# A change to a kernel

A Trainium2 kernel in raw Bass. Each change is traced through the code before it is run; then its result is given, and at the end why.

## The inputs

From the reference program:

~~~python
kernel_name = 'mk_seq_postln_d1_jaxref_r4_1a40e1'
_drawn_inputs = setup_inputs
def setup_inputs(seed: int=0):
    np.random.seed(seed)
    _w = jnp.asarray
    def _L0_attn_setup():
        import jax, jax.numpy as jnp
        import numpy as np
        import math
        B, N, E, D = (4, 2048, 256, 64)
        key = jax.random.key(seed)
        kx, kq, kk, kv, ko = jax.random.split(key, 5)
        x = jax.random.normal(kx, (B, N, E), dtype=jnp.float32)
        wq = jnp.sign(jax.random.normal(kq, (D, E), dtype=jnp.float32)) / math.sqrt(E)
        wk = jnp.sign(jax.random.normal(kk, (D, E), dtype=jnp.float32)) / math.sqrt(E)
        wv = jnp.sign(jax.random.normal(kv, (D, E), dtype=jnp.float32)) / math.sqrt(E)
        wo = jnp.sign(jax.random.normal(ko, (E, D), dtype=jnp.float32)) / math.sqrt(D)
        return {'x': x, 'wq': wq, 'wk': wk, 'wv': wv, 'wo': wo}
    _L0_attn_in = _L0_attn_setup()
    def _L0_ffn_setup():
        import jax, jax.numpy as jnp
        import numpy as np
        D_IN, D_HID = (256, 1024)
        def _ternary(key, shape):
            return jax.random.randint(key, shape, -1, 2).astype(jnp.float32)
        def _tlin(x, w, s):
            return jnp.einsum('bsi,oi->bso', x, w) * s
        key = jax.random.key(seed)
        ks = jax.random.split(key, 12)
        inv = lambda fan: 1.0 / np.sqrt(fan).astype(np.float32)
        return {'x': jax.random.normal(ks[0], (4, 512, D_IN), dtype=jnp.float32), 'w1_w': _ternary(ks[1], (D_HID, D_IN)), 'w1_s': jax.random.uniform(ks[2], (D_HID,), dtype=jnp.float32) * inv(D_IN), 'w2_w': _ternary(ks[3], (D_HID, D_IN)), 'w2_s': jax.random.uniform(ks[4], (D_HID,), dtype=jnp.float32) * inv(D_IN), 'h1_w': _ternary(ks[5], (D_HID, D_HID)), 'h1_s': jax.random.uniform(ks[6], (D_HID,), dtype=jnp.float32) * inv(D_HID), 'h2_w': _ternary(ks[7], (D_HID, D_HID)), 'h2_s': jax.random.uniform(ks[8], (D_HID,), dtype=jnp.float32) * inv(D_HID), 'w3_w': _ternary(ks[9], (D_IN, D_HID)), 'w3_s': jax.random.uniform(ks[10], (D_IN,), dtype=jnp.float32) * inv(D_HID)}
    _L0_ffn_in = _L0_ffn_setup()
    _d = {'L0_attn_x': _L0_attn_in['x'], 'L0_attn_wq': _L0_attn_in['wq'], 'L0_attn_wk': _L0_attn_in['wk'], 'L0_attn_wv': _L0_attn_in['wv'], 'L0_attn_wo': _L0_attn_in['wo'], 'L0_ffn_w1_w': _L0_ffn_in['w1_w'], 'L0_ffn_w1_s': _L0_ffn_in['w1_s'], 'L0_ffn_w2_w': _L0_ffn_in['w2_w'], 'L0_ffn_w2_s': _L0_ffn_in['w2_s'], 'L0_ffn_h1_w': _L0_ffn_in['h1_w'], 'L0_ffn_h1_s': _L0_ffn_in['h1_s'], 'L0_ffn_h2_w': _L0_ffn_in['h2_w'], 'L0_ffn_h2_s': _L0_ffn_in['h2_s'], 'L0_ffn_w3_w': _L0_ffn_in['w3_w'], 'L0_ffn_w3_s': _L0_ffn_in['w3_s']}
    _x0 = _d['L0_attn_x']
    _d['L0_attn_x'] = jax.random.normal(jax.random.fold_in(jax.random.key(seed), 1), (1, 4096, 256), dtype=_x0.dtype)
    del _x0
    return _d
def setup_inputs(seed=0):
    import zlib
    import numpy as np
    out = dict(_drawn_inputs(seed))
    spreads = {}
    factors = {'L0_ffn_w1_w': 8.0,
     'L0_ffn_w1_s': 8.0,
     'L0_ffn_w2_w': 8.0,
     'L0_ffn_w2_s': 8.0,
     'L0_ffn_h1_w': 8.0,
     'L0_ffn_h1_s': 8.0,
     'L0_ffn_h2_w': 8.0,
     'L0_ffn_h2_s': 8.0,
     'L0_ffn_w3_w': 8.0,
     'L0_ffn_w3_s': 8.0}
    for name, (base, spread) in spreads.items():
        noise = np.random.default_rng([zlib.crc32(name.encode()), seed]).standard_normal(out[name].shape)
        drawn = base * np.exp(spread * noise) if base else spread * noise
        out[name] = jnp.asarray(drawn.astype(out[name].dtype))
    for name, factor in factors.items():
        out[name] = (out[name] * factor).astype(out[name].dtype)
    return out
~~~

## The kernel

This version passes the check below. Parts that the changes do not touch are left out, as marked.

~~~python
import math
import concourse.bass as bass
from concourse import mybir
from contextlib import ExitStack
P = 128
TOK, E, D, HID = 4096, 256, 64, 1024
BLK = 512
NB = TOK // BLK
NP = NB // 2
TPB = BLK // P
EC = E // P
HC = HID // P
HALF = HID // 2
KH = HC // 2
EPS = 1e-5
CTX_SCALE = math.sqrt(3.0 / D)
NCST = 4
WCH = 1024
W1_AT, W2_AT = 0, EC * HID
FRONT = [*range(2, NB), 0, 1]
NPROD = 7
USES = 18
# ... lines 23 to 31 stand in the diff
WARM_START, WARM_TR, WARM_L1 = 7, 3, 4
TR1_AFTER = 5
def quarters(p):
    return (0, 1, 2, 3, 4, 5) if p % 2 == 0 else (1, 0, 3, 2, 5, 4)
def homes(p, l):
    a, b, c, d, e, f = quarters(p)
    return (a, b, c, d, e, f) if l == 0 else (f, e, b, a, c, d)
def slot_of(p, u):
    return (u - 2 if p == NP - 1 and u >= 16 else u) % SLOTS
def operand_home(p, u):
    if u < 2 * NPROD:
        x11, x21, x12, x22, t2, _ = homes(p, u // NPROD)
        return (x11, x21, t2, x11, x21, x12, x22)[u % NPROD]
    x11, x21, _, _, t2, c11 = homes(p, 1)
    return (c11, t2, x11, x21)[u - 2 * NPROD]
def build(nc, xT_in, xr_in, wkv_src, wq_in, wo_in, w1_in, w2_in, h1_in, h2_in, w3_src, sc_in, s3_in, out):
    f32, f32r, i32, u16 = mybir.dt.float32, mybir.dt.float32r, mybir.dt.int32, mybir.dt.uint16
    ALU, ACT, AX = mybir.AluOpType, mybir.ActivationFunctionType, mybir.AxisListType
    ctx = ExitStack()
    with ctx:
# ... lines 52 to 63 left out
        w12 = sb("w12", [P, 2 * EC * HID], f32r)
        w3_at = top[0]
        w3 = sb("w3", [P, HC, E], f32r)
# ... lines 67 to 72 left out
        R = [sb(f"R{i}", [P, 2, KH, BLK], f32r) for i in range(SLOTS)]
# ... lines 74 to 105 left out
        unit = [over(f"unit{i}", unit_at[i], [P, 4, HALF]) for i in range(NU)]
        beside = [over(f"beside{i}", beside_at[i], [P, HALF]) for i in range(NU)]
        scaled = U[:, 1, 2:4, :].rearrange("p a n -> p (a n)").rearrange("p (t e) -> p t e", e=E)
        ps = ctx.enter_context(nc.psum_tensor("ps", [P, 8, BLK], f32))
# ... lines 110 to 119 left out
        unit_in = [sem(f"unit_in{i}") for i in range(NU)]
        unit_out = [sem(f"unit_out{i}") for i in range(NU)]
# ... lines 122 to 124 left out
        combo_step, combos_made, bits_done = sem("combo_step"), sem("combos_made"), sem("bits_done")
        flagsum, fsum_done, flag_done = sem("flagsum"), sem("fsum_done"), sem("flag_done")
# ... lines 127 to 129 left out
        q_ready, qhi_done, qlo_done = sem("q_ready"), sem("qhi_done"), sem("qlo_done")
# ... lines 131 to 134 left out
        prod, cp_done, add_done, gelu_done = sem("prod"), sem("cp_done"), sem("add_done"), sem("gelu_done")
        w3a, w3c, w3b, w3_used = sem("w3a"), sem("w3c"), sem("w3b"), sem("w3_used")
        sum_done = [sem(f"sum_done{i}") for i in range(2)]
# ... lines 138 to 141 left out
        norm_done = [sem(f"norm_done{i}") for i in range(2)]
# ... lines 143 to 164 left out
        def n_gelu(L, i, j):
            return 16 * L + 4 * i + j + 1
# ... lines 167 to 187 left out
        def _(sp):
# ... lines 189 to 196 left out
            def load_w12(i):
                at = i * EC * HID
                sp.wait_ge(w12_relayed[i], 16)
                sp.dma_start(w12[:, at:at + EC * HID].bitcast(f32), w12_dram[:, at:at + EC * HID]).then_inc(w12_in[i], 16)
# ... lines 201 to 204 left out
            def load_unit(i):
                if i >= 6:
                    sp.wait_ge(l1_tile, 2 * HC * (i - 5))
                src = sources[i // KH].rearrange("p (h i n) -> p h i n", h=2, i=KH)[:, :, i % KH, :]
                sp.dma_start(unit[i][:, :, :].rearrange("p (h a) n -> p h (a n)", h=2), src).then_inc(unit_in[i], 16)
            def store_unit(i):
                sp.wait_ge(combos_made, i + 1)
                sp.dma_start(combos[:, i // KH, 0:4, i % KH, :], unit[i][:, :, :]).then_inc(unit_out[i], 16)
                sp.dma_start(combos[:, i // KH, 4, i % KH, :], beside[i][:, :]).then_inc(unit_out[i], 16)
# ... lines 214 to 223 left out
            def store_block(b):
                sp.wait_ge(norm_done[1], b + 1)
# ... lines 226 to 234 left out
            load_unit(0)
            sp.wait_ge(kv_ready, 1)
            load_x(FRONT[4], 0)
            sp.wait_ge(kv_ready, 2)
            load_x(FRONT[5], 1)
            load_unit(1)
            sp.wait_ge(kv_ready, 3)
            load_x(FRONT[6], 2)
            sp.wait_ge(kv_ready, 4)
            load_x(FRONT[7], 3)
            relay_w12(0)
            relay_w12(1)
            sp.wait_ge(kv_ready, 5)
            load_rows(0)
            load_unit(2)
            load_w12(0)
            sp.wait_ge(kv_ready, 6)
            load_rows(1)
            load_w12(1)
# ... lines 254 to 272 stand in the diff
            for p in range(NP):
                g = 2 * NPROD * p
                load_ring(g + 3)
                if p > 0:
                    store_block(2 * p - 2)
                load_ring(g + 4)
                if p > 0:
                    store_block(2 * p - 1)
                    if p < NP - 1:
                        sp.wait_ge(stored[0], 16 * p)
                        load_x(2 * p + 2, (2 * p + 2) % 4)
                load_ring(g + 5)
# ... lines 285 to 299 stand in the diff
                        sp.wait_ge(unit_out[5], UNIT_STORED)
                        sp.wait_ge(bits_done, n_bits("sums", 5))
                        sp.dma_start(w3[:, :, :].rearrange("p k e -> p (k e)").bitcast(f32), w3_dram).then_inc(w3_in, 16)
            store_block(NB - 2)
            for q in range(TPB):
                sp.wait_ge(tile_norm[1], q + 1)
                at = (NB - 1) * TPB * E + q * E
                sp.dma_start(out[:, at:at + E], xr[:, 3, q * E:(q + 1) * E]).then_inc(stored[1], 16)
            sp.wait_ge(stored[0], NP * 16)
            sp.wait_ge(stored[1], (NP - 1 + TPB) * 16)
        @block.gpsimd
        def _(pool):
            nc.gpsimd.memset(ident[:, :], 0.0).then_inc(made, 1)
            pool.wait_ge(made, 1)
            nc.gpsimd.affine_select(out=ident[:, :], in_=ident[:, :], compare_op=ALU.not_equal, fill=1.0, base=0,
                                    pattern=[[-1, P]], channel_multiplier=1).then_inc(made, 1)
            nc.gpsimd.memset(ones[:, :], 1.0).then_inc(made, 1)
            nc.gpsimd.memset(nhalf[:, :], -0.5).then_inc(made, 1)
# ... lines 318 to 320 left out
            def combine(i):
                w11, w21, w12_, w22 = (unit[i][:, a, :] for a in range(4))
                pool.wait_ge(unit_in[i], 16)
                pool.wait_ge(bits_done, n_bits("whole", i))
                if i in (4, 5):
                    pool.wait_ge(op_ready, 2)
                if i >= 6:
                    pool.wait_ge(h_made, 2 * HC)
                nc.gpsimd.tensor_tensor(beside[i][:, :], w11, w21, ALU.subtract).then_inc(combo_step, 1)
                pool.wait_ge(combo_step, 3 * i + 1)
                nc.gpsimd.tensor_tensor(w21, w21, w22, ALU.add).then_inc(combo_step, 1)
                pool.wait_ge(combo_step, 3 * i + 2)
                nc.gpsimd.tensor_tensor(w11, w21, w11, ALU.subtract).then_inc(combo_step, 1)
                pool.wait_ge(combo_step, 3 * i + 3)
                nc.gpsimd.tensor_tensor(w12_, w12_, w11, ALU.subtract).then_inc(combos_made, 1)
            def inverse_deviation(ln, n):
                k = (n - ln) % 2
                pool.wait_ge(aggr_done[ln], n)
                nc.gpsimd.tensor_tensor(ve[ln][:, k, :], mv[ln][:, k, :, 1], eps[:, :], ALU.add).then_inc(ve_done[ln], 1)
                pool.wait_ge(ve_done[ln], n)
                nc.gpsimd.tensor_tensor(rstd[ln][:, k, :], ve[ln][:, k, :], nhalf[:, :], ALU.pow).then_inc(rstd_done[ln], 1)
            def inverse_deviation_tilewise(ln):
                for q in range(TPB):
                    pool.wait_ge(tile_aggr[ln], q + 1)
                    nc.gpsimd.tensor_tensor(ve[ln][:, ln, q:q + 1], mv[ln][:, ln, q, 1:2], eps[:, 0:1], ALU.add).then_inc(tile_ve[ln], 1)
                    pool.wait_ge(tile_ve[ln], q + 1)
                    nc.gpsimd.tensor_tensor(rstd[ln][:, ln, q:q + 1], ve[ln][:, ln, q:q + 1], nhalf[:, 0:1], ALU.pow).then_inc(tile_rstd[ln], 1)
            def quarter_made(p, l, which, c):
                if l == 0:
                    pool.wait_ge(h_made, HC * (2 * p + which // 2) + KH * (which % 2) + c + 1)
                else:
                    pool.wait_ge(gelu_done, n_gelu(2 * p, (0, 1, 3, 2)[which], c))
            def differences(p, l):
                L = 2 * p + l
                x11, _, x12, x22, t2 = (quarter[i] for i in homes(p, l)[:5])
                for c in range(KH):
# ... lines 357 to 360 left out
                    pool.wait_ge(t_done, n_t(L, 2 * c))
                    if l == 1:
                        pool.wait_ge(lo_done, n_split(p, 5, c))
                    elif p > 0:
                        pool.wait_ge(lo_done, n_split(p - 1, 16, c))
                    else:
                        pool.wait_ge(unit_out[0], UNIT_STORED)
                        pool.wait_ge(bits_done, n_bits("sums", 0))
                    nc.gpsimd.tensor_tensor(t2[:, c, :], x22[:, c, :], x12[:, c, :], ALU.subtract).then_inc(t_done, 1)
            def further_differences(p, l):
                L, u0 = 2 * p + l, NPROD * l
                x11, x21, _, _, t2 = (quarter[i] for i in homes(p, l)[:5])
                for c in range(KH):
                    pool.wait_ge(lo_done, n_split(p, u0, c))
                    pool.wait_ge(t_done, n_t(L, 2 * c + 1))
                    nc.gpsimd.tensor_tensor(x11[:, c, :], t2[:, c, :], x11[:, c, :], ALU.subtract).then_inc(t_done, 1)
                for c in range(KH):
# ... lines 378 to 398 stand in the diff
                    inverse_deviation(0, 2 * p + 3)
                further_differences(p, 1)
                inverse_deviation(1, 2 * p + 1)
            inverse_deviation_tilewise(1)
        @block.scalar
        def _(act):
            taken = [0]
            def bits(src, s, col):
                if taken[0]:
                    act.wait_ge(bits_done, taken[0])
                taken[0] += 1
                nc.scalar.activation(junk[:, 0:src.shape[1]], src, ACT.Copy, accum_out=lowf[:, s, col:col + 1]).then_inc(bits_done, 1)
            def bits_of_w12(i):
                act.wait_ge(w12_in[i // EC], 16)
                bits(low_halves(w12[:, i * WCH:(i + 1) * WCH]), 0, i)
            def bits_of_whole(i):
                act.wait_ge(unit_in[i], 16)
                bits(low_halves(unit[i][:, :, :].rearrange("p a n -> p (a n)")), 1 + i // KH, 3 * (i % KH))
            def bits_of_sums(i):
                act.wait_ge(combos_made, i + 1)
                bits(low_halves(unit[i][:, 0:3, :].rearrange("p a n -> p (a n)")), 1 + i // KH, 3 * (i % KH) + 1)
                bits(low_halves(beside[i][:, :]), 1 + i // KH, 3 * (i % KH) + 2)
            def bits_of_w3(h):
                act.wait_ge(w3_in, 16)
                bits(low_halves(w3[:, h * KH:(h + 1) * KH, :].rearrange("p k e -> p (k e)")), 3, h)
            def hi_of_q(b, bank):
                act.wait_ge(q_ready, b + 1)
                if b >= 2:
# ... lines 427 to 432 stand in the diff
                if b in (2, 3):
                    act.wait_ge(unit_out[b + 4], UNIT_STORED)
                for c in range(EC):
                    nc.scalar.copy(x1T[b % 2][:, 0, c, :], ps[:, bank + c, :]).then_inc(trhi_done, 1)
            def silu(beta, j, base):
                act.wait_ge(l1_tile, 2 * HC * beta + 2 * j + 1)
                if beta > 0 or j >= 2:
                    act.wait_ge(h_made, HC * beta + j - 1)
                if beta == 2 and j == 0:
                    act.wait_ge(unit_out[6], UNIT_STORED)
                    act.wait_ge(unit_out[7], UNIT_STORED)
                nc.scalar.activation(sg[:, j % 2, :], ps[:, base + (2 * j) % 4, :], ACT.Silu, scale=sc[:, 0, j:j + 1]).then_inc(silu_done, 1)
            def slot_free(p, u):
                if p == NP - 1 and u >= 16:
                    act.wait_ge(w3a, NP)
                    return
                p, u = (p, u - SLOTS) if u >= SLOTS else (p - 1, u + USES - SLOTS)
# ... lines 450 to 461 left out
            def hi(p, u, c):
                L, n = 2 * p + u // NPROD, u % NPROD
                if u >= 2 * NPROD:
                    act.wait_ge(gelu_done, n_gelu(2 * p + 1, u - 2 * NPROD, c))
# ... lines 466 to 470 left out
                else:
                    act.wait_ge(gelu_done, n_gelu(2 * p, {0: 0, 1: 1, 6: 2}[n], c))
                slot_free(p, u)
                nc.scalar.copy(R[slot_of(p, u)][:, 0, c, :], quarter[operand_home(p, u)][:, c, :]).then_inc(hi_done, 1)
            def copy_out(L, i, j):
                act.wait_ge(prod, n_prod(L, (0, 2, 3)[i], j))
                if i == 1:
                    act.wait_ge(gelu_done, n_gelu(L, 0, j))
                elif L > 0:
                    act.wait_ge(gelu_done, n_gelu(L - 1, 3 if i == 0 else 2, j))
# ... lines 481 to 484 left out
                if i == 2 and L % 2 == 0 and L > 0:
                    act.wait_ge(sum_done[1], L)
                nc.scalar.copy(U[:, 1 if i == 2 else 0, j, :], ps[:, B + j, :]).then_inc(cp_done, 1)
            def gelu(p, l, i, j):
# ... lines 489 to 501 left out
                elif i == 1:
                    act.wait_ge(prod, n_prod(L, 4, j))
                    src, dst = ps[:, B + j, :], t2
                    act.wait_ge(lo_done, n_split(p, u0 + 2, j))
                    act.wait_ge(t_done, n_t(L, 15))
                elif i == 2:
                    act.wait_ge(add_done, n_add(L, 1, j))
                    src, dst = U[:, 1, j, :], x11
                    act.wait_ge(lo_done, n_split(p, u0 + 3, j))
                else:
                    act.wait_ge(add_done, n_add(L, 2, j))
                    src, dst = U[:, 0, j, :], x21
                    act.wait_ge(lo_done, n_split(p, u0 + 4, j))
                nc.scalar.activation(quarter[dst][:, j, :], src, ACT.Gelu, scale=sc[:, 2 + l, chunk:chunk + 1]).then_inc(gelu_done, 1)
            def hidden(p, l):
                L, u0 = 2 * p + l, NPROD * l
                more = p < NP - 1
                for j in range(KH):
# ... lines 520 to 541 stand in the diff
                            hi_of_q(2 * p + 2 + i, A + i)
                        else:
                            hi_of_transposed(2 * p + 2 + i, A + 2 * i)
# ... lines 545 to 558 stand in the diff
                    for c in range(KH):
                        hi(p, u0 + 9, c)
                for j in range(KH):
                    gelu(p, l, 3, j)
                    if l == 0:
                        hi(p, u0 + 8, j)
                    elif not more:
                        hi(p, u0 + 10, j)
            act.wait_ge(made, 6)
            nc.scalar.activation(rstd[1][:, 0, 0:1], ones[:, :], ACT.Silu)
            bits_of_whole(0)
            bits_of_sums(0)
            bits_of_whole(1)
# ... lines 572 to 600 stand in the diff
                if p < NP - 1:
                    beta = 2 * p + 2
                    for j in range(HC):
                        silu(beta, j, B)
                        hi(p, 15 + j // KH, j % KH)
                    for j in range(HC):
                        silu(beta + 1, j, B)
                        if j < KH:
                            hi(p, 17, j)
                        else:
                            hi(p + 1, 0, j - KH)
                    for c in range(KH):
                        hi(p + 1, 1, c)
        @block.vector
        def _(dve):
            def flag_out(s):
                dve.wait_ge(flagsum, s + 1)
                nc.vector.tensor_reduce(fsum[:, s:s + 1], flag_at(s), AX.X, ALU.max).then_inc(fsum_done, 1)
                dve.wait_ge(fsum_done, s + 1)
                nc.vector.tensor_scalar(flag[:, s:s + 1], fsum[:, s:s + 1], 0.0, None, ALU.is_gt).then_inc(flag_done, 1)
# ... lines 621 to 630 left out
            def residual1(b, bank):
                dve.wait_ge(op_ready, b + 1)
                dve.wait_ge(xf_in[b % 4], xf_rows(b))
                nc.vector.tensor_tensor(xr[:, b % 4, :], ps[:, bank:bank + 2, :].rearrange("p a n -> p (a n)"),
                                        xr[:, b % 4, :], ALU.add).then_inc(sum_done[0], 1)
            def residual2(b):
                if b % 2 == 0:
                    dve.wait_ge(w3a, b // 2 + 1)
                else:
                    dve.wait_ge(w3b, b // 2 + 1)
                nc.vector.tensor_tensor(scaled, rows_of(b), s3b[:, :].unsqueeze(1).broadcast_to([P, TPB, E]),
                                        ALU.mult).then_inc(w3_used, 1)
                dve.wait_ge(w3_used, b + 1)
                nc.vector.tensor_tensor(xr[:, b % 4, :], scaled.rearrange("p t e -> p (t e)"), xr[:, b % 4, :],
                                        ALU.add).then_inc(sum_done[1], 1)
            def stats(ln, b, n):
                y = xr[:, b % 4, :].rearrange("p (t e) -> p t e", e=E)
                dve.wait_ge(sum_done[ln], n)
                if n > 2:
                    dve.wait_ge(norm_done[ln], n - 2)
                elif b == 2:
                    dve.wait_ge(tile_norm[0], TPB)
                for q in range(TPB):
                    last = nc.vector.bn_stats(st[ln][:, b % 2, q, :], y[:, q, :])
                last.then_inc(stats_done[ln], 1)
                dve.wait_ge(stats_done[ln], n)
# ... lines 657 to 670 stand in the diff
                dve.wait_ge(silu_done, HC * beta + j + 1)
                dve.wait_ge(l1_tile, 2 * HC * beta + 2 * j + 2)
                nc.vector.scalar_tensor_tensor(quarter[dst][:, j % KH, :], ps[:, base + (2 * j + 1) % 4, :], sc[:, 1, j:j + 1],
                                               sg[:, j % 2, :], ALU.mult, ALU.mult).then_inc(h_made, 1)
            def lo(p, u, c):
                r = R[slot_of(p, u)]
                if p == 0 and u < 2:
                    chunks = KH * u + c + 1
                    dve.wait_ge(h_made, chunks)
                    nc.vector.tensor_copy(r[:, 0, c, :], quarter[operand_home(p, u)][:, c, :]).then_inc(hi_early, 1)
                    dve.wait_ge(hi_early, chunks)
                else:
                    dve.wait_ge(hi_done, n_hi(p, u, c))
                nc.vector.tensor_tensor(r[:, 1, c, :], quarter[operand_home(p, u)][:, c, :], r[:, 0, c, :].bitcast(f32),
                                        ALU.subtract).then_inc(lo_done, 1)
            def add_first(L, j):
                dve.wait_ge(cp_done, n_copy(L, 0, j))
                dve.wait_ge(prod, n_prod(L, 1, j))
# ... lines 689 to 697 left out
            def hidden(p, l):
# ... lines 699 to 701 left out
                if l == 0 and p > 0:
                    residual2(2 * p - 1)
                    stats(1, 2 * p - 1, 2 * p)
# ... lines 705 to 711 left out
                if l == 0 and p > 0:
                    normalise(1, 2 * p - 1, 2 * p)
                if l == 1 and more:
                    normalise(0, a, a)
                for j in range(KH):
                    lo(p, u0 + 4, j)
                if l == 1 and more:
                    normalise(0, b, b)
                for j in range(KH):
                    lo(p, u0 + 5, j)
                if more:
                    for i in range(2):
                        if l == 0:
                            lo_of_q(a + i, A + i)
                        else:
                            lo_of_transposed(a + i, A + 2 * i)
                for j in range(KH):
                    lo(p, u0 + 6, j)
                for j in range(KH + 1):
                    if j < KH:
                        add_fourth(L, j)
                    if j > 0:
# ... lines 734 to 741 stand in the diff
                if l == 1 and not more:
                    for c in range(KH):
                        lo(p, u0 + 8, c)
# ... lines 745 to 750 stand in the diff
                        lo(p, u0 + 8, j - 1)
                    if j > 0 and l == 1 and not more:
                        lo(p, u0 + 10, j - 1)
                if l == 0 and more:
                    stats(0, a, a)
                    stats(0, b, b)
            nc.vector.memset(zeros[:, :], 0.0).then_inc(zeros_made, 1)
            for f in range(NB):
                dve.wait_ge(kv_ready, f + 1)
                if f >= 2:
                    dve.wait_ge(et_ready, f - 1)
                nc.vector.tensor_copy(kv[f % 2][:, :], ps[:, f % 2, :]).then_inc(kv_out, 1)
            dve.wait_ge(et_ready, NB)
            nc.vector.tensor_copy(ET[:, :, :], ps[0:D, 2, 0:D].unsqueeze(1).broadcast_to([D, 2, D])).then_inc(et_out, 1)
            dve.wait_ge(t1_ready, 1)
            nc.vector.tensor_scalar(T1[:, :], ps[:, 3, 0:E], CTX_SCALE, None, ALU.mult).then_inc(t1_out, 1)
            dve.wait_ge(t1_out, 1)
            nc.vector.tensor_copy(T1s[:, 0, :], T1[:, :]).then_inc(t1_split, 1)
# ... lines 769 to 771 left out
            def normalised_tilewise(ln, b, add, early):
                y = xr[:, b % 4, :].rearrange("p (t e) -> p t e", e=E)
                def normalise_tile(q):
                    dve.wait_ge(tile_rstd[ln], q + 1)
                    nc.vector.tensor_scalar(y[:, q, :], y[:, q, :], mv[ln][:, ln, q, 0:1], rstd[ln][:, ln, q:q + 1],
                                            ALU.subtract, ALU.mult).then_inc(tile_norm[ln], 1)
                for q in range(TPB):
                    add(q, y[:, q, :]).then_inc(tile_sum[ln], 1)
                    dve.wait_ge(tile_sum[ln], q + 1)
                    nc.vector.bn_stats(st[ln][:, ln, q, :], y[:, q, :]).then_inc(tile_stats[ln], 1)
                    dve.wait_ge(tile_stats[ln], q + 1)
                    nc.vector.bn_aggr(mv[ln][:, ln, q, :], st[ln][:, ln, q, :]).then_inc(tile_aggr[ln], 1)
                    if 1 <= q <= early:
                        normalise_tile(q - 1)
                    elif ln == 0:
                        lo_of_q(1, 7)
                for q in range(early, TPB):
                    normalise_tile(q)
            def attention_residual(q, y):
                dve.wait_ge(*((op_tile, q + 1) if q < TPB - 1 else (op_ready, 1)))
                return nc.vector.tensor_tensor(y, ps[:, q, 0:E], y, ALU.add)
            def down_residual(q, y):
                dve.wait_ge(w3b, NP - 1 + q + 1)
                nc.vector.tensor_tensor(scaled[:, q, :], tail_rows(q), s3b[:, :], ALU.mult).then_inc(tile_scaled, 1)
                dve.wait_ge(tile_scaled, q + 1)
                return nc.vector.tensor_tensor(y, scaled[:, q, :], y, ALU.add)
            dve.wait_ge(xf_in[0], xf_rows(0))
            normalised_tilewise(0, 0, attention_residual, TPB - 1)
            flag_out(0)
            lo_of_transposed(0, 6)
            residual1(1, 4)
            dve.wait_ge(cst_in, 16 * NCST)
            for j in range(HC):
# ... lines 805 to 811 stand in the diff
            for j in range(HC):
                gate(0, 1, j, A)
                lo(0, j // KH, j % KH)
                if j == 4:
                    flag_out(1)
            for p in range(NP):
                hidden(p, 0)
                hidden(p, 1)
                if p < NP - 1:
                    beta = 2 * p + 2
                    for j in range(HC):
# ... lines 823 to 838 stand in the diff
            stats(1, NB - 2, NB - 1)
            normalise(1, NB - 2, NB - 1)
            normalised_tilewise(1, NB - 1, down_residual, 1)
        @block.tensor
        def _(pe):
            def q_products(b, chunks, bank):
                xt = xr[:, (b + 2) % 4 if b < 2 else b % 4, :].rearrange("p (t c n) -> p t c n", c=EC, t=TPB)
                for c in chunks:
                    last = nc.tensor.matmul(ps[:, bank, :], wq[:, c, :], xt[:, :, c, :], start=c == 0, stop=c == EC - 1)
                    if c == EC - 1:
                        last.then_inc(q_ready, 1)
            def kv_products(f):
                if f == 0:
                    pe.wait_ge(x_first, 16)
                else:
                    pe.wait_ge(xf_in[f % 4], 16 * (f // 4 + 1))
                if f >= 2:
                    pe.wait_ge(kv_out, f - 1)
                xt = xr[:, f % 4, :].rearrange("p (t c n) -> p t c n", c=EC, t=TPB)
                for q in range(TPB):
                    if f == 0 and q == 1:
                        pe.wait_ge(xf_in[0], 16)
                    for c in range(EC):
                        last = nc.tensor.matmul(ps[:, f % 2, q * P:(q + 1) * P], xt[:, q, c, :], wkv[:, c, :],
                                                start=c == 0, stop=c == EC - 1)
                last.then_inc(kv_ready, 1)
            def energy(f):
                pe.wait_ge(kv_out, f + 1)
                for q in range(TPB):
                    k, v = kv[f % 2][:, q * P:q * P + D], kv[f % 2][:, q * P + D:(q + 1) * P]
                    last = nc.tensor.matmul(ps[0:D, 2, 0:D], v, k, start=(f == 0 and q == 0),
                                            stop=(f == NB - 1 and q == TPB - 1))
                last.then_inc(et_ready, 1)
# ... lines 872 to 874 left out
            def attention_out(b, to, tilewise=False):
                pe.wait_ge(qlo_done, b + 1)
                for q in range(TPB):
                    for part in range(2):
                        if tilewise and q == 0:
                            pe.wait_ge(t1_split, part + 1)
                        last = nc.tensor.matmul(to(q), qs[b % 2][:, q * P:(q + 1) * P], T1s[:, part, :],
                                                start=part == 0, stop=part == 1)
                    if tilewise and q < TPB - 1:
                        last.then_inc(op_tile, 1)
                last.then_inc(op_ready, 1)
            def transposes(b, bank, tilewise=False):
                if not tilewise:
                    pe.wait_ge(norm_done[0], b)
                y = xr[:, b % 4, :].rearrange("p (t e) -> p t e", e=E)
                for q in range(TPB):
                    if tilewise:
                        pe.wait_ge(tile_norm[0], q + 1)
                    for c in range(EC):
                        last = nc.tensor.transpose(ps[:, bank + c, q * P:(q + 1) * P], y[:, q, c * P:(c + 1) * P], ident[:, :])
                    if tilewise and q < TPB - 1:
                        keep_clock(WARM_TR, 0)
                last.then_inc(tr_ready, 1)
            def flag_sum(s):
                pe.wait_ge(bits_done, (n_bits("w12", 3), n_bits("sums", KH - 1), n_bits("sums", NU - 1), n_bits("w3", 1))[s])
                at = lowf[:, :, :].rearrange("p s c -> p (s c)") if s == 3 else lowf[:, s, :]
                nc.tensor.matmul(flag_at(s), ones[:, :], at, start=True, stop=True).then_inc(flagsum, 1)
# ... lines 902 to 910 left out
            def l1_free(beta, t):
# ... lines 912 to 917 left out
                elif beta > 0:
                    pe.wait_ge(gelu_done, n_gelu(2 * p - 1, 1, t))
            def l1(beta, base, view, side=None):
                for t in range(2 * HC):
                    j, at = t // 2, (W1_AT, W2_AT)[t % 2]
                    l1_free(beta, t)
                    for c in range(EC):
# ... lines 925 to 928 left out
                        w = view(w12[:, at + c * HID + j * P:at + c * HID + (j + 1) * P])
                        for part in range(2):
                            last = nc.tensor.matmul(ps[:, base + t % 4, :], w, view(x1T[beta % 2][:, part, c, :]),
                                                    start=c == 0 and part == 0, stop=c == EC - 1 and part == 1)
                    last.then_inc(l1_tile, 1)
                    if side is not None:
                        side(t)
            def bank_free(p, l, n, j):
                L = 2 * p + l
                if n == 0 and l == 0:
                    if j == 0:
                        pe.wait_ge(h_made, 2 * HC * (p + 1))
                        if p == 0:
                            pe.wait_ge(sum_done[0], 1)
                            pe.wait_ge(trlo_done, 2 * EC)
                elif n == 0:
                    pe.wait_ge(gelu_done, n_gelu(L - 1, 1, j))
                    if p < NP - 1 and j == 0:
                        pe.wait_ge(sum_done[0], 2 * p + 3)
# ... lines 948 to 951 left out
                        else:
                            pe.wait_ge(w3_used, 2 * p)
                elif n == 1:
                    pe.wait_ge(add_done, n_add(L - 1, 2, j))
                elif n in (2, 3, 4):
                    pe.wait_ge(cp_done, n_copy(L, n - 2, j))
                elif n == 5:
                    pe.wait_ge(add_done, n_add(L, 0, j))
                    if p < NP - 1 and j == 0:
                        if l == 0:
                            pe.wait_ge(qlo_done, 2 * p + 4)
                        else:
                            pe.wait_ge(trlo_done, EC * (2 * p + 4))
                else:
                    pe.wait_ge(add_done, n_add(L, 1, j))
            def product(p, l, n, view):
                L, u = 2 * p + l, NPROD * l + n
# ... lines 969 to 974 stand in the diff
                    for k in range(KH):
                        if j == 0:
                            pe.wait_ge(lo_done, n_split(p, u, k))
                        w = view(ring[:, g % SLOTS, k, j * P:(j + 1) * P])
                        for part in range(2):
                            last = nc.tensor.matmul(ps[:, bank + j, :], w, view(R[slot_of(p, u)][:, part, k, :]),
                                                    start=n in (0, 1, 5) and k == 0 and part == 0,
                                                    stop=n in (1, 4, 6) and k == KH - 1 and part == 1, skip_group_check=True)
                    last.then_inc(prod, 1)
            def hidden(p, l, view):
                L = 2 * p + l
                more = p < NP - 1
                a, b = 2 * p + 2, 2 * p + 3
                for n in range(4):
                    product(p, l, n, view)
                if more:
                    for i in range(2):
                        if l == 0:
                            pe.wait_ge(xf_in[(a + i) % 4], xf_T(a + i))
                            pe.wait_ge(add_done, n_add(L, 0, i))
                            q_products(a + i, range(EC), A + i)
                        else:
                            pe.wait_ge(add_done, n_add(L, 0, 2 * i + 1))
# ... lines 998 to 1010 stand in the diff
                    pe.wait_ge(gelu_done, n_gelu(L, 1, 0))
                    flag_sum(3)
                if not more and l == 1:
                    w3_half(NB - 2, 0, view)
                    w3_half(NB - 2, 1, view)
                product(p, l, 6, view)
            def w3_half(b, half, view):
                p, u = b // 2, 14 + 2 * (b % 2) + half
                at = {14: 0, 15: KH, 16: KH, 17: 0}[u]
                first = u in (14, 16)
                slot = R[slot_of(p, u)]
                if first and b < NB - 2:
                    for j in range(2 * (b % 2), 2 * (b % 2) + 2):
                        pe.wait_ge(add_done, n_add(2 * p + 1, 2, j))
                elif first:
                    for j in range(2 * (b % 2), 2 * (b % 2) + 2):
                        pe.wait_ge(gelu_done, n_gelu(2 * p + 1, 1, j))
# ... lines 1028 to 1031 left out
                for x in range(KH):
                    for y in range(TPB):
# ... lines 1034 to 1036 left out
                        w = view(w3[:, at + k, :])
                        for part in range(2):
                            last = nc.tensor.matmul(tail_rows(q) if b == NB - 1 else rows_of(b)[:, q, :], view(slot[:, part, k, q * P:(q + 1) * P]), w,
                                                    start=first and k == 0 and part == 0 and (q % 2 == 0 or b == NB - 1),
                                                    stop=not first and k == KH - 1 and part == 1, skip_group_check=True)
                    if tail:
                        last.then_inc(w3b, 1)
                if u == 15:
                    last.then_inc(w3a, 1)
                if u == 16:
                    last.then_inc(w3c, 1)
                if u == 17 and not tail:
                    last.then_inc(w3b, 1)
# ... lines 1050 to 1068 left out
            flag_sum(0)
            keep_clock(WARM_L1, 1)
            load_flag(0)
            def first_l1(view):
# ... lines 1073 to 1076 left out
                def flag_side(t):
                    if t == HC:
                        pe.wait_ge(trlo_done, 2 * EC)
                        flag_sum(1)
# ... lines 1081 to 1132 left out
~~~

## The check

Each version is built for the chip and then run in the instruction-level simulator with its race detector on. The run must end, and the outputs must be finite and agree with the reference within bounds. A version can fail by a data race, a semaphore race, a deadlock, NaN or inf, wrong values, a read of memory that it has not written, or a refusal by the build. The simulator fills memory that was never written with NaN and refuses most reads of bytes that still belong to an earlier tile. The race detector takes semaphore waits and drains, with what follows from them, as order. Queue order serves between TensorE's matmuls and transposes, except in the row-tile case below; on another engine it does not order a compute instruction's write after an earlier compute instruction's read, whatever the distance. It also counts as data races, when nothing orders them, two engines on one PSUM bank and 32-partition quadrant, reads included; two matmuls from different row tiles of one tiling mode into one bank and quadrant; and two Pool instructions in which different Q7 cores both read or both write the same 16 partitions, the cores being counted from each operand's start partition. A wait on an engine's compute instruction covers its earlier compute instructions. Most reads of SBUF or PSUM bytes last written under another tensor's name are refused, padding included.

## Change 1, to the kernel above

~~~diff
--- before.py
+++ after.py
@@ -23,9 +23,9 @@
 SLOTS = 3
 NU = 2 * KH
 BITS = 3 * KH
-BIT_ORDER = [("whole", 0), ("sums", 0), ("whole", 1), ("sums", 1), ("whole", 2), *[("w12", i) for i in range(4)],
-             ("sums", 2), ("whole", 3), ("sums", 3), ("whole", 4), ("sums", 4), ("whole", 5), ("sums", 5), ("whole", 6),
-             ("whole", 7), ("sums", 6), ("sums", 7), ("w3", 0), ("w3", 1)]
+BIT_ORDER = [("whole", 0), ("sums", 0), ("whole", 1), ("sums", 1), *[("w12", i) for i in range(4)],
+             ("whole", 2), ("whole", 3), ("sums", 2), ("sums", 3), ("whole", 4), ("sums", 4), ("whole", 5), ("whole", 6),
+             ("whole", 7), ("sums", 5), ("sums", 6), ("sums", 7), ("w3", 0), ("w3", 1)]
 def n_bits(what, i):
     upto = BIT_ORDER.index((what, i)) + 1
     return sum(2 if kind == "sums" else 1 for kind, _ in BIT_ORDER[:upto])
@@ -254,19 +254,18 @@
             load_unit(3)
             store_unit(0)
             store_unit(1)
+            load_unit(4)
             relay_hidden(0)
+            load_unit(5)
             store_unit(2)
-            load_unit(4)
             load_ring(0)
             load_ring(1)
             store_unit(3)
-            load_unit(5)
             load_ring(2)
             load_unit(6)
             store_unit(4)
             load_unit(7)
             relay_hidden(1)
-            store_unit(5)
             load_x(2, 2)
             load_x(3, 3)
             sp.dma_start(w3_dram, w3_src).then_inc(w3_relayed, 16)
@@ -285,15 +284,18 @@
                 if 0 < p < NP - 1:
                     sp.wait_ge(stored[1], 16 * p)
                     load_x(2 * p + 3, (2 * p + 3) % 4)
+                if p == 0:
+                    store_unit(5)
                 load_ring(g + 6)
                 if p == 0:
                     store_unit(6)
-                    store_unit(7)
                 if p < NP - 1:
                     for b in (2 * p + 2, 2 * p + 3):
                         sp.wait_ge(q_ready, b + 1)
                         load_rows(b)
                 for n in range(7, 14 if p == NP - 1 else 17):
+                    if p == 0 and n == 8:
+                        store_unit(7)
                     load_ring(g + n)
                     if p == 0 and n == 9:
                         sp.wait_ge(w3_relayed, 16)
@@ -378,21 +380,20 @@
                     pool.wait_ge(lo_done, n_split(p, u0 + 1, c))
                     nc.gpsimd.tensor_tensor(x21[:, c, :], x21[:, c, :], t2[:, c, :], ALU.subtract).then_inc(t_done, 1)
             combine(0)
+            combine(1)
             inverse_deviation_tilewise(0)
-            combine(1)
             combine(2)
             inverse_deviation(0, 1)
             combine(3)
             combine(4)
-            combine(5)
             for p in range(NP):
                 differences(p, 0)
                 if p > 0:
                     inverse_deviation(1, 2 * p)
                 further_differences(p, 0)
                 if p == 0:
-                    combine(6)
-                    combine(7)
+                    for i in range(5, NU):
+                        combine(i)
                 differences(p, 1)
                 if p < NP - 1:
                     inverse_deviation(0, 2 * p + 2)
@@ -427,6 +428,7 @@
                     act.wait_ge(op_ready, b - 1)
                 if b in (2, 3):
                     act.wait_ge(unit_out[b + 2], UNIT_STORED)
+                    act.wait_ge(bits_done, n_bits("sums", b + 2))
                 nc.scalar.copy(qs[b % 2][:, :], ps[:, bank, :]).then_inc(qhi_done, 1)
             def hi_of_transposed(b, bank):
                 act.wait_ge(tr_ready, b + 1)
@@ -520,22 +522,21 @@
                     copy_out(L, 0, j)
                     hi(p, u0 + 2, j)
                 if L == 0:
-                    bits_of_sums(5)
+                    bits_of_whole(5)
                 for j in range(KH):
                     gelu(p, l, 0, j)
                     hi(p, u0 + 3, j)
-                if L == 0:
-                    bits_of_whole(6)
                 for j in range(KH):
                     copy_out(L, 1, j)
                     hi(p, u0 + 4, j)
                 if L == 0:
-                    bits_of_whole(7)
+                    bits_of_whole(6)
                 for j in range(KH):
                     copy_out(L, 2, j)
                     hi(p, u0 + 5, j)
                 if L == 0:
-                    bits_of_sums(6)
+                    bits_of_whole(7)
+                    bits_of_sums(5)
                 if more:
                     for i in range(2):
                         if l == 0:
@@ -545,14 +546,15 @@
                 for j in range(KH):
                     gelu(p, l, 1, j)
                     hi(p, u0 + 6, j)
-                if L == 0:
-                    bits_of_sums(7)
                 if L == 1:
                     for h in range(2):
                         bits_of_w3(h)
                 for j in range(KH):
                     gelu(p, l, 2, j)
                     hi(p, u0 + 7, j)
+                if L == 0:
+                    bits_of_sums(6)
+                    bits_of_sums(7)
                 if l == 1 and not more:
                     for c in range(KH):
                         hi(p, u0 + 8, c)
@@ -572,29 +574,28 @@
             hi_of_q(0, 6)
             hi_of_q(1, 7)
             bits_of_sums(1)
-            bits_of_whole(2)
             for i in range(4):
                 bits_of_w12(i)
             act.wait_ge(cst_in, 16 * NCST)
             hi_of_transposed(0, 6)
             for j in range(HC):
                 silu(0, j, A)
-                if j == 1:
+                if j == 0:
+                    bits_of_whole(2)
+                if j == 2:
+                    bits_of_whole(3)
+                if j == 5:
                     bits_of_sums(2)
-                if j == 3:
-                    bits_of_whole(3)
                 if j == 6:
                     hi_of_transposed(1, 6)
-                if j == 7:
-                    bits_of_sums(3)
             for j in range(HC):
                 silu(1, j, A)
-                if j == 1:
+                if j == 0:
+                    bits_of_sums(3)
+                if j == 2:
                     bits_of_whole(4)
-                if j == 5:
+                if j == 7:
                     bits_of_sums(4)
-                if j == 7:
-                    bits_of_whole(5)
             for p in range(NP):
                 hidden(p, 0)
                 hidden(p, 1)
@@ -657,14 +658,13 @@
                 for q in range(TPB):
                     last = nc.vector.bn_aggr(mv[ln][:, b % 2, q, :], st[ln][:, b % 2, q, :])
                 last.then_inc(aggr_done[ln], 1)
-            def normalise(ln, b, n, tiles=range(TPB)):
+            def normalise(ln, b, n):
                 y = xr[:, b % 4, :].rearrange("p (t e) -> p t e", e=E)
                 dve.wait_ge(rstd_done[ln], n)
-                for q in tiles:
+                for q in range(TPB):
                     last = nc.vector.tensor_scalar(y[:, q, :], y[:, q, :], mv[ln][:, b % 2, q, 0:1], rstd[ln][:, b % 2, q:q + 1],
                                                    ALU.subtract, ALU.mult)
-                if tiles[-1] == TPB - 1:
-                    last.then_inc(norm_done[ln], 1)
+                last.then_inc(norm_done[ln], 1)
             def gate(p, beta, j, base):
                 x11, x21, x12, x22 = homes(p, 0)[:4]
                 dst = ((x11, x21), (x12, x22))[beta % 2][j // KH]
@@ -734,8 +734,6 @@
                         lo(p, u0 + 7, j - 1)
                 if p == 0 and l == 1:
                     flag_out(3)
-                if p == 0 and l == 0:
-                    flag_out(2)
                 if l == 0 and more:
                     residual1(a, B)
                     residual1(b, B + 2)
@@ -745,6 +743,8 @@
                     for c in range(KH):
                         lo(p, u0 + 9, c)
                 for j in range(KH + 1):
+                    if L == 0 and j == KH - 1:
+                        flag_out(2)
                     if j < KH:
                         add_third(L, j)
                     if j > 0 and l == 0:
@@ -805,7 +805,7 @@
                 gate(0, 0, j, A)
                 if j == 0:
                     stats(0, 1, 1)
-                if j == 3:
+                if j == 4:
                     normalise(0, 1, 1)
                 if j == 7:
                     lo_of_transposed(1, 6)
@@ -823,16 +823,14 @@
                         gate(p + 1, beta, j, B)
                         lo(p, 15 + j // KH, j % KH)
                     residual2(2 * p)
+                    stats(1, 2 * p, 2 * p + 1)
+                    normalise(1, 2 * p, 2 * p + 1)
                     for j in range(HC):
                         gate(p + 1, beta + 1, j, B)
                         if j < KH:
                             lo(p, 17, j)
                         else:
                             lo(p + 1, 0, j - KH)
-                        if j == 1:
-                            stats(1, 2 * p, 2 * p + 1)
-                        if j >= KH:
-                            normalise(1, 2 * p, 2 * p + 1, (j - KH,))
                     for c in range(KH):
                         lo(p + 1, 1, c)
             residual2(NB - 2)
@@ -969,6 +967,9 @@
                 g = NPROD * L + n
                 bank = B if n in (0, 2, 3, 4) else A
                 for j in range(KH):
+                    if L == 0 and n == 6 and j == KH - 1:
+                        pe.wait_ge(sum_done[0], 3)
+                        flag_sum(2)
                     bank_free(p, l, n, j)
                     if j == 0:
                         pe.wait_ge(ring_in[g % SLOTS], 16 * (g // SLOTS + 1))
@@ -998,13 +999,8 @@
                             transposes(a + i, A + 2 * i)
                 product(p, l, 4, view)
                 product(p, l, 5, view)
-                if p == 0 and l == 0:
-                    pe.wait_ge(gelu_done, n_gelu(L, 1, KH - 1))
-                    flag_sum(2)
                 if l == 0 and more:
                     for i in range(2):
-                        if p == 0 and i == 1:
-                            pe.wait_ge(fsum_done, 3)
                         pe.wait_ge(gelu_done, n_gelu(L, 1, 2 * i + 1))
                         attention_out(a + i, lambda q, at=B + 2 * i: ps[:, at + q // 2, q % 2 * E:(q % 2 + 1) * E])
                 if p == 0 and l == 1:
~~~

### Trace

1. Hunks, in order.
- `BIT_ORDER`: every value of `n_bits` after sums 1.
- SP prologue: `load_unit(4)` and `load_unit(5)` move earlier; `store_unit(5)` leaves.
- SP loop: `store_unit(5)` before ring 6, `store_unit(7)` before ring 8.
- Pool: `combine(1)` before the tilewise deviation; `combine(5)` after `further_differences(0, 0)`.
- `hi_of_q`: a new wait on `bits_done` for b = 2, 3.
- ACT `hidden` and the two silu loops: bits calls re-placed.
- DVE `normalise`: the `tiles` argument goes.
- DVE `hidden`: `flag_out(2)` moves into the `add_third` loop at j = 3.
- DVE first gates: `normalise(0, 1, 1)` moves from j = 3 to j = 4. Middle gates: `stats` and `normalise` of LN 1 before the second loop.
- PE `product`: at L = 0, n = 6, j = 3, a wait on `sum_done[0]` and `flag_sum(2)`.
- PE `hidden`: the old `flag_sum(2)` goes, with its waits on `gelu_done` and `pe.wait_ge(fsum_done, 3)`.

2. Does `BIT_ORDER` match ACT's order? New counts: whole0 1, sums0 3, whole1 4, sums1 6, w12 7 to 10, whole2 11, whole3 12, sums2 14, sums3 16, whole4 17, sums4 19, whole5 20, whole6 21, whole7 22, sums5 24, sums6 26, sums7 28, w3 29 and 30. ACT issues sums1, w12 0 to 3, then whole2, whole3, sums2 (j = 0, 2, 5), sums3, whole4, sums4 (j = 0, 2, 7), then whole5, whole6, whole7, sums5, sums6, sums7, then w3. They agree.

3. Do Pool and ACT wait on each other? `combine(1)` needs count 4, issued by ACT before `hi_of_q(0, 6)`, so the tilewise deviation follows. `combine(2)` needs 11, after silu(0,0), which needs the first normalised block; Pool has made its deviation by then. sums2 after silu(0,5) needs combos_made 3, given by `combine(2)`. `flag_sum(1)` needs 16, and ACT reaches sums3 after silu(1,0). No cycle is found in these.

4. `normalise(0, 1, 1)` after gate j = 4 now needs l1_tile 10 rather than 8. Where PE places `transposes(1, ...)` in the first l1 is left out, so this cannot be settled either way from the printed lines.

5. SP: does `store_unit(5)` stall the rings? It waits for combos_made 6. `combine(5)` follows `further_differences(0, 0)`, which needs lo of u = 0, 1 and t_done, and count 20, which ACT gives after the `copy_out(L, 0, j)` loop. Rings 4 and 5 are already requested by then. `store_unit(7)` before ring 8 needs count 22, given before sums5. Both end. `load_unit(4)` and `load_unit(5)` now start after combos_made 2; `unit_at` is left out, so what their bytes held before is not visible.

6. `hi_of_q(3)` overwrites bytes guarded by unit 5's store. `bits_of_sums(5)` reads `beside[5]` on ACT, and ACT queue order does not order a write after a read here. The new `act.wait_ge(bits_done, n_bits("sums", b + 2))` waits for 24, issued just before, so it closes. For `hi_of_transposed(2)` and `(3)`, the bits calls of sums7 wait for 26 and then 27, so the reads of units 6 and 7 are seen; `bits_of_w3` waits for 28 before `silu(2, 0)` writes `sg`.

7. LN 1 `normalise` waits for `rstd_done[1]` = 2p+1, which Pool makes after `further_differences(p, 1)`. Nothing there needs the second gate loop, and every caller uses all tiles. Closed.

8. `flag_sum(2)`: can PE get past it? It waits for sum_done[0] = 3: `residual1(1, 4)`, then blocks 2 and 3, both before `add_third` on DVE, fed by `attention_out` before product 6. It waits for bits 28: sums6 and sums7 follow the gelu i = 2 loop, which needs `add_done` of product 5's sums. ACT does not need product 6 for that. DVE runs add_third 0 to 2, then waits for flagsum 3. No deadlock.

9. Where does `flag_at(2)` lie? Its definition is left out, but the old code bounds it. All eight banks are A and B: `residual1(1, 4)` and `transposes(1, 6)` with the p = 0 waits of `bank_free` put B at 4 to 7 and A at 0 to 3. At the old place product 5 had left open sums in A, to which product 6 adds (`start=n in (0, 1, 5)`); a `start=True` flag matmul there would clear bits, which the Trainium skill's PSUM page says makes the next matmul overwrite. So it is in B. The old code let `attention_out(a)` write B and B+1 with no wait for the flag, and waited for `fsum_done` 3 before i = 1 wrote B+2 and B+3. Hence `flag_at(2)` is in bank 6 or 7; the old wait on gelu KH-1, the reader of B+3, points to 7. The new sum_done wait, freeing B after `residual1(b, B + 2)`, agrees.

10. Who writes banks 6 and 7 next? `product(0, 1, 0)` has n = 0, bank B, `start=True`, and writes B+2 at j = 2 and B+3 at j = 3. The reader of the flag is DVE: `nc.vector.tensor_reduce(fsum[:, s:s + 1], flag_at(s), AX.X, ALU.max).then_inc(fsum_done, 1)`. What orders that read before this write, now that `pe.wait_ge(fsum_done, 3)` is gone?

11. PE waits from `flag_sum(2)` onward, one by one.
- Product 6, j = 3: `add_done` n_add(0,1,3), incremented before the `add_third` loop.
- Product (0,1,0), j = 0: gelu_done n_gelu(0,1,0); sum_done[0] = 3, before `flag_out(2)`.
- ring_in[1] = 48: ring 7 comes from SP behind ring 6 and store 6, neither of which is printed as waiting for flag 2.
- `lo_done` of u = 7: DVE issues `lo(p, u0 + 7, j - 1)` beside `add_fourth`, before the residuals and so before `flag_out(2)`.
- j = 1, 2, 3: gelu_done n_gelu(0,1,j), at most 8.
None lies after the reduce. `add_done` n_add(0,2,3), which does lie after it, is first asked for at n = 1 by `pe.wait_ge(add_done, n_add(L - 1, 2, j))`, one product too late.

12. Could the omitted lines of `bank_free` hold the order? They stand before an `else:` with `w3_used, 2 * p`, nested two levels inside a branch. That fits a branch for bank rows read by `residual2`, with its first half in the omitted lines. A wait for `fsum_done` 3 there would have repeated the one in the old `hidden`. Nothing printed supplies it.

13. Compare the other flags. Flag 1's read precedes the later gates, so h_made 16 covers it before product (0,0,0). Flag 3's read precedes `add_third` of L = 1, as before the change. Only flag 2 lost its cover.

14. Ranking. The unordered pair is the DVE reduce of `flag_at(2)` against the start matmul of `product(0, 1, 0)` into the same bank and quadrants. It exists on every schedule. The PSUM page of the Trainium skill treats a TensorE write beside a VectorE read of one bank and quadrant as a collision. The unseen places in steps 4 and 5 remain lesser risks. The forecast is a data race on PSUM.

Verdict before the run: it fails with a data race (chance of passing: 12 in 100).

### Result

The version passed the check. It also gave the right result on a Trainium2 chip.

## Why change 1 passed

A near version failed with a data race:

~~~text
RaceCondition: Single-core race (core 0)
READ(beside5_108) without proper synchronization with prior op WRITE(qs1_66) which is DVE instruction #106, but this READ is only synchronized with DVE instructions through #100.
Prior Instruction I-3046 : DVE TensorTensor wait:S[qhi_done]>=4 out=[dt.float32r@qs1_66_set+32768:[[512, 64], [1, 512]]] in=[dt.float32@ps_set+262656:[[4096, 64], [1, 512]], dt.float32@qs1_66_set+32768:[[512, 64], [1, 512]]] op=AluOpType.subtract  update:S[qlo_done]++1
[cut]
~~~

From that version to this one:

~~~diff
--- before.py
+++ after.py
@@ -429,4 +429,5 @@
                 if b in (2, 3):
                     act.wait_ge(unit_out[b + 2], UNIT_STORED)
+                    act.wait_ge(bits_done, n_bits("sums", b + 2))
                 nc.scalar.copy(qs[b % 2][:, :], ps[:, bank, :]).then_inc(qhi_done, 1)
             def hi_of_transposed(b, bank):
@@ -536,4 +537,5 @@
                 if L == 0:
                     bits_of_whole(7)
+                    bits_of_sums(5)
                 if more:
                     for i in range(2):
@@ -545,6 +547,4 @@
                     gelu(p, l, 1, j)
                     hi(p, u0 + 6, j)
-                if L == 0:
-                    bits_of_sums(5)
                 if L == 1:
                     for h in range(2):
~~~

The easiest break is the `beside[5]` read ahead of `hi_of_q(3)`. That call first waits for `unit_out[5]`, because `qs[1]` reuses the bytes of `beside[5]`. The store wait covers the DMA reads, not ACT's own read in `bits_of_sums(5)`.

In the near version `bits_of_sums(5)` came after the gelu i = 1 loop, behind `hi_of_q`. The message names exactly this: a READ of `beside5_108` against the earlier DVE WRITE of `qs1_66`, an instruction waiting for `qhi_done>=4`, that is b = 3. The read was ordered with DVE only through #100, the write was #106.

Now the call stands before `hi_of_q`, and `act.wait_ge(bits_done, n_bits("sums", b + 2))` asks for 24 at b = 3, the count of the `beside` read itself. The copy therefore follows the read, and the DVE subtract follows the copy through `qhi_done`. The wait is needed beside the move: by the check's rule, queue order on ACT does not order a write after an earlier read. Before the change, `bits_of_whole(6)`, with its wait on `taken[0]`, came after sums 5 and before `hi_of_q`; now sums 5 is the last bits call there. The move without the wait was not run.

The trace in hindsight. The forecast was wrong. Step 11 went wrong: it claimed the PE waits "one by one" but went from product 6 directly to product (0,1,0), taking the two `hidden` calls as adjacent.

The printed code shows what flag 2 is for. `lowf[:, 1 + i // KH, ...]` puts units 4 to 7 in set 2, the second hidden weights; DVE raises `flag_done` after the reduce; PE has `load_flag(0)` after `flag_sum(0)`, with only `keep_clock(WARM_L1, 1)` between them; and each `hidden(p, l, view)` takes a chosen `view`. A flag for the weights of `hidden(0, 1)` is useful only if PE takes it before that product. The likely cover is therefore a wait on `flag_done` 3, which comes after the reduce has read `flag_at(2)`.

Step 12 tested only `bank_free`, and step 13's "Only flag 2 lost its cover" falls with it. Step 14's "exists on every schedule" was too strong. Step 1's "every value of `n_bits` after sums 1" was also false: sums 3 (16), whole 4 (17), sums 4 (19), whole 5 (20), sums 6 (26), sums 7 (28) and both w3 counts are the same in the old order. Step 6 reached the real risk and closed it soundly.

To carry over. When a read of reused bytes moves next to their overwrite on ACT, check for a semaphore wait on that read's own count. When a wait on a result's read is removed, follow the result to its consumer before calling the reuse unordered.
